# Splitting the packed bias and mask rows into an early and a late group, with the startup loads redistributed over two DMA queues

A Trainium2 kernel in raw Bass, reviewed for correctness before it was run.

## The reference

~~~python
import numpy as np
import jax
import jax.numpy as jnp
def _softmax(x, axis=-1):
    return jax.nn.softmax(x, axis=axis)
def _gelu(x):
    return jax.nn.gelu(x, approximate=True)
def _silu(x):
    return jax.nn.silu(x)
def _sigmoid(x):
    return jax.nn.sigmoid(x)
def _layernorm(x, axis=-1, eps=1e-05):
    m = jnp.mean(x, axis=axis, keepdims=True)
    v = jnp.var(x, axis=axis, keepdims=True)
    return (x - m) / jnp.sqrt(v + eps)
def _scatter_add(tgt, idx, src, axis=0):
    return tgt.at[idx].add(src)
def _segment_sum(src, seg, n):
    return jax.ops.segment_sum(src, seg, n)
kernel_name = 'mk_xattn_seq_d2_seqx_r8_fb2a8a'
def setup_inputs(seed: int=0):
    np.random.seed(seed)
    _w = jnp.asarray
    def _rec_inputs():
        import jax
        import jax.numpy as jnp
        _rk = jax.random.key(seed)
        x = 7.22e-05 + 1 * jax.random.normal(jax.random.fold_in(_rk, 1), (128, 64, 128), jnp.float32)
        _lenS = 64 - jax.random.randint(jax.random.fold_in(_rk, 7), (128,), 0, max(1, 64 // 4) + 1, jnp.int32)
        _lenS2 = 64 - jax.random.randint(jax.random.fold_in(_rk, 8), (128,), 0, max(1, 64 // 4) + 1, jnp.int32)
        _ctx_1024P = jax.random.normal(jax.random.fold_in(_rk, 11), (128, 16, 128), jnp.float32)
        _ctx_1024c = jax.random.dirichlet(jax.random.fold_in(_rk, 511), 0.3 * jnp.ones((16,), jnp.float32), (128, 64))
        _ctx_1024t = jnp.einsum('bsk,bkd->bsd', _ctx_1024c, _ctx_1024P)
        _ctx_1024t = _ctx_1024t * jax.lax.rsqrt(jnp.mean(jnp.square(_ctx_1024t)) + 1e-12) * 0.953939
        ctx_1024 = 4.13588e-05 + 0.999923 * (_ctx_1024t + 0.3 * jax.random.normal(jax.random.fold_in(_rk, 611), (128, 64, 128), jnp.float32))
        _validS = jnp.arange(64)[None, :] < _lenS[:, None]
        _validS2 = jnp.arange(64)[None, :] < _lenS2[:, None]
        _causal = jnp.tril(jnp.ones((64, 64), dtype=bool))
        mask_BxS2_ik0 = jnp.where(jnp.broadcast_to(_validS2[:, :], (128, 64)), 0, 1).astype(jnp.int32)
        return (x, ctx_1024, mask_BxS2_ik0)
    x, ctx_1024, mask_BxS2_ik0 = _rec_inputs()
    def _L0_xattn_setup():
        import jax, jax.numpy as jnp
        import numpy as np
        H = 16
        EPS = 1e-05
        key = jax.random.key(seed)
        ks = jax.random.split(key, 12)
        B, S, D = (4, 256, 128)
        sc = 1.0 / np.sqrt(D)
        return {'queries': jax.random.normal(ks[0], (B, S, D), jnp.float32), 'keys': jax.random.normal(ks[1], (B, S, D), jnp.float32), 'values': jax.random.normal(ks[2], (B, S, D), jnp.float32), 'attention_mask': jax.random.randint(ks[3], (B, S), 0, 2, jnp.int32), 'Wq': jax.random.normal(ks[4], (D, D), jnp.float32) * sc, 'bq': jnp.zeros((D,), jnp.float32), 'Wk': jax.random.normal(ks[5], (D, D), jnp.float32) * sc, 'bk': jnp.zeros((D,), jnp.float32), 'Wv': jax.random.normal(ks[6], (D, D), jnp.float32) * sc, 'bv': jnp.zeros((D,), jnp.float32), 'gamma': jnp.ones((D,), jnp.float32), 'beta': jnp.zeros((D,), jnp.float32)}
    _L0_xattn_all = _L0_xattn_setup()
    _L0_xattn_in = {k: v for k, v in _L0_xattn_all.items() if k in ('Wq', 'bq', 'Wk', 'bk', 'Wv', 'bv', 'gamma', 'beta')}
    del _L0_xattn_all
    def _L1_xattn_setup():
        import jax, jax.numpy as jnp
        import numpy as np
        import math
        D_MODEL = 128
        NUM_HEADS = 16
        D_FF = 512
        EPS = 1e-05
        def _linear_params(key, fan_in, fan_out):
            k1, k2 = jax.random.split(key)
            bound = 1.0 / math.sqrt(fan_in)
            W = jax.random.uniform(k1, (fan_in, fan_out), jnp.float32, -bound, bound)
            b = jax.random.uniform(k2, (fan_out,), jnp.float32, -bound, bound)
            return (W, b)
        def _layernorm(x, g, b):
            mu = jnp.mean(x, axis=-1, keepdims=True)
            var = jnp.mean((x - mu) ** 2, axis=-1, keepdims=True)
            return (x - mu) * jax.lax.rsqrt(var + EPS) * g + b
        def _mha(q_in, kv_in, wq, bq, wk, bk, wv, bv, wo, bo):
            B, Sq, D = q_in.shape
            Skv = kv_in.shape[1]
            H, dk = (NUM_HEADS, D // NUM_HEADS)
            Q = (q_in @ wq + bq).reshape(B, Sq, H, dk).transpose(0, 2, 1, 3)
            K = (kv_in @ wk + bk).reshape(B, Skv, H, dk).transpose(0, 2, 1, 3)
            V = (kv_in @ wv + bv).reshape(B, Skv, H, dk).transpose(0, 2, 1, 3)
            scores = jnp.einsum('bhqd,bhkd->bhqk', Q, K) / math.sqrt(dk)
            probs = jax.nn.softmax(scores, axis=-1)
            attn = jnp.einsum('bhqk,bhkd->bhqd', probs, V)
            attn = attn.transpose(0, 2, 1, 3).reshape(B, Sq, D)
            return attn @ wo + bo
        key = jax.random.key(seed)
        keys = jax.random.split(key, 16)
        src = jax.random.normal(keys[0], (4, 256, D_MODEL), jnp.float32)
        tgt = jax.random.normal(keys[1], (4, 256, D_MODEL), jnp.float32)
        sa_wq, sa_bq = _linear_params(keys[2], D_MODEL, D_MODEL)
        sa_wk, sa_bk = _linear_params(keys[3], D_MODEL, D_MODEL)
        sa_wv, sa_bv = _linear_params(keys[4], D_MODEL, D_MODEL)
        sa_wo, sa_bo = _linear_params(keys[5], D_MODEL, D_MODEL)
        ca_wq, ca_bq = _linear_params(keys[6], D_MODEL, D_MODEL)
        ca_wk, ca_bk = _linear_params(keys[7], D_MODEL, D_MODEL)
        ca_wv, ca_bv = _linear_params(keys[8], D_MODEL, D_MODEL)
        ca_wo, ca_bo = _linear_params(keys[9], D_MODEL, D_MODEL)
        ff_w1, ff_b1 = _linear_params(keys[10], D_MODEL, D_FF)
        ff_w2, ff_b2 = _linear_params(keys[11], D_FF, D_MODEL)
        ones = jnp.ones((D_MODEL,), jnp.float32)
        zeros = jnp.zeros((D_MODEL,), jnp.float32)
        return dict(src=src, tgt=tgt, sa_wq=sa_wq, sa_bq=sa_bq, sa_wk=sa_wk, sa_bk=sa_bk, sa_wv=sa_wv, sa_bv=sa_bv, sa_wo=sa_wo, sa_bo=sa_bo, ca_wq=ca_wq, ca_bq=ca_bq, ca_wk=ca_wk, ca_bk=ca_bk, ca_wv=ca_wv, ca_bv=ca_bv, ca_wo=ca_wo, ca_bo=ca_bo, ff_w1=ff_w1, ff_b1=ff_b1, ff_w2=ff_w2, ff_b2=ff_b2, ln1_g=ones, ln1_b=zeros, ln2_g=ones, ln2_b=zeros, ln3_g=ones, ln3_b=zeros)
    _L1_xattn_all = _L1_xattn_setup()
    _L1_xattn_in = {k: v for k, v in _L1_xattn_all.items() if k in ('sa_wq', 'sa_bq', 'sa_wk', 'sa_bk', 'sa_wv', 'sa_bv', 'sa_wo', 'sa_bo', 'ca_wq', 'ca_bq', 'ca_wk', 'ca_bk', 'ca_wv', 'ca_bv', 'ca_wo', 'ca_bo', 'ff_w1', 'ff_b1', 'ff_w2', 'ff_b2', 'ln1_g', 'ln1_b', 'ln2_g', 'ln2_b', 'ln3_g', 'ln3_b')}
    del _L1_xattn_all
    return {'x': x, 'ctx_1024': ctx_1024, 'mask_BxS2_ik0': mask_BxS2_ik0, 'L0_xattn_Wq': _L0_xattn_in['Wq'], 'L0_xattn_bq': _L0_xattn_in['bq'], 'L0_xattn_Wk': _L0_xattn_in['Wk'], 'L0_xattn_bk': _L0_xattn_in['bk'], 'L0_xattn_Wv': _L0_xattn_in['Wv'], 'L0_xattn_bv': _L0_xattn_in['bv'], 'L0_xattn_gamma': _L0_xattn_in['gamma'], 'L0_xattn_beta': _L0_xattn_in['beta'], 'L1_xattn_sa_wq': _L1_xattn_in['sa_wq'], 'L1_xattn_sa_bq': _L1_xattn_in['sa_bq'], 'L1_xattn_sa_wk': _L1_xattn_in['sa_wk'], 'L1_xattn_sa_bk': _L1_xattn_in['sa_bk'], 'L1_xattn_sa_wv': _L1_xattn_in['sa_wv'], 'L1_xattn_sa_bv': _L1_xattn_in['sa_bv'], 'L1_xattn_sa_wo': _L1_xattn_in['sa_wo'], 'L1_xattn_sa_bo': _L1_xattn_in['sa_bo'], 'L1_xattn_ca_wq': _L1_xattn_in['ca_wq'], 'L1_xattn_ca_bq': _L1_xattn_in['ca_bq'], 'L1_xattn_ca_wk': _L1_xattn_in['ca_wk'], 'L1_xattn_ca_bk': _L1_xattn_in['ca_bk'], 'L1_xattn_ca_wv': _L1_xattn_in['ca_wv'], 'L1_xattn_ca_bv': _L1_xattn_in['ca_bv'], 'L1_xattn_ca_wo': _L1_xattn_in['ca_wo'], 'L1_xattn_ca_bo': _L1_xattn_in['ca_bo'], 'L1_xattn_ff_w1': _L1_xattn_in['ff_w1'], 'L1_xattn_ff_b1': _L1_xattn_in['ff_b1'], 'L1_xattn_ff_w2': _L1_xattn_in['ff_w2'], 'L1_xattn_ff_b2': _L1_xattn_in['ff_b2'], 'L1_xattn_ln1_g': _L1_xattn_in['ln1_g'], 'L1_xattn_ln1_b': _L1_xattn_in['ln1_b'], 'L1_xattn_ln2_g': _L1_xattn_in['ln2_g'], 'L1_xattn_ln2_b': _L1_xattn_in['ln2_b'], 'L1_xattn_ln3_g': _L1_xattn_in['ln3_g'], 'L1_xattn_ln3_b': _L1_xattn_in['ln3_b']}
def reference(x, ctx_1024, mask_BxS2_ik0, L0_xattn_Wq, L0_xattn_bq, L0_xattn_Wk, L0_xattn_bk, L0_xattn_Wv, L0_xattn_bv, L0_xattn_gamma, L0_xattn_beta, L1_xattn_sa_wq, L1_xattn_sa_bq, L1_xattn_sa_wk, L1_xattn_sa_bk, L1_xattn_sa_wv, L1_xattn_sa_bv, L1_xattn_sa_wo, L1_xattn_sa_bo, L1_xattn_ca_wq, L1_xattn_ca_bq, L1_xattn_ca_wk, L1_xattn_ca_bk, L1_xattn_ca_wv, L1_xattn_ca_bv, L1_xattn_ca_wo, L1_xattn_ca_bo, L1_xattn_ff_w1, L1_xattn_ff_b1, L1_xattn_ff_w2, L1_xattn_ff_b2, L1_xattn_ln1_g, L1_xattn_ln1_b, L1_xattn_ln2_g, L1_xattn_ln2_b, L1_xattn_ln3_g, L1_xattn_ln3_b):
    import jax
    import jax.numpy as jnp
    def _L0_xattn_ref(queries, keys, values, attention_mask, Wq, bq, Wk, bk, Wv, bv, gamma, beta):
        import jax, jax.numpy as jnp
        import numpy as np
        H = 16
        EPS = 1e-05
        B, S, D = queries.shape
        dh = D // H
        q = jax.nn.relu(jnp.einsum('bsd,de->bse', queries, Wq) + bq)
        k = jax.nn.relu(jnp.einsum('bsd,de->bse', keys, Wk) + bk)
        v = jax.nn.relu(jnp.einsum('bsd,de->bse', values, Wv) + bv)
        q_ = q.reshape(B, S, H, dh).transpose(0, 2, 1, 3)
        k_ = k.reshape(B, S, H, dh).transpose(0, 2, 1, 3)
        v_ = v.reshape(B, S, H, dh).transpose(0, 2, 1, 3)
        scores = jnp.einsum('bhqd,bhkd->bhqk', q_, k_) / jnp.sqrt(jnp.float32(dh))
        m = attention_mask[:, None, :, None].astype(bool)
        scores = jnp.where(m, scores, jnp.float32(1e-09))
        a = jax.nn.softmax(scores, axis=-1)
        o = jnp.einsum('bhqk,bhkd->bhqd', a, v_)
        o = o.transpose(0, 2, 1, 3).reshape(B, S, D)
        x = o + queries
        mu = jnp.mean(x, axis=-1, keepdims=True)
        var = jnp.mean(jnp.square(x - mu), axis=-1, keepdims=True)
        return (x - mu) * jax.lax.rsqrt(var + EPS) * gamma + beta
    def _L1_xattn_ref(src, tgt, sa_wq, sa_bq, sa_wk, sa_bk, sa_wv, sa_bv, sa_wo, sa_bo, ca_wq, ca_bq, ca_wk, ca_bk, ca_wv, ca_bv, ca_wo, ca_bo, ff_w1, ff_b1, ff_w2, ff_b2, ln1_g, ln1_b, ln2_g, ln2_b, ln3_g, ln3_b):
        import jax, jax.numpy as jnp
        import numpy as np
        import math
        D_MODEL = 128
        NUM_HEADS = 16
        D_FF = 512
        EPS = 1e-05
        def _linear_params(key, fan_in, fan_out):
            k1, k2 = jax.random.split(key)
            bound = 1.0 / math.sqrt(fan_in)
            W = jax.random.uniform(k1, (fan_in, fan_out), jnp.float32, -bound, bound)
            b = jax.random.uniform(k2, (fan_out,), jnp.float32, -bound, bound)
            return (W, b)
        def _layernorm(x, g, b):
            mu = jnp.mean(x, axis=-1, keepdims=True)
            var = jnp.mean((x - mu) ** 2, axis=-1, keepdims=True)
            return (x - mu) * jax.lax.rsqrt(var + EPS) * g + b
        def _mha(q_in, kv_in, wq, bq, wk, bk, wv, bv, wo, bo):
            B, Sq, D = q_in.shape
            Skv = kv_in.shape[1]
            H, dk = (NUM_HEADS, D // NUM_HEADS)
            Q = (q_in @ wq + bq).reshape(B, Sq, H, dk).transpose(0, 2, 1, 3)
            K = (kv_in @ wk + bk).reshape(B, Skv, H, dk).transpose(0, 2, 1, 3)
            V = (kv_in @ wv + bv).reshape(B, Skv, H, dk).transpose(0, 2, 1, 3)
            scores = jnp.einsum('bhqd,bhkd->bhqk', Q, K) / math.sqrt(dk)
            probs = jax.nn.softmax(scores, axis=-1)
            attn = jnp.einsum('bhqk,bhkd->bhqd', probs, V)
            attn = attn.transpose(0, 2, 1, 3).reshape(B, Sq, D)
            return attn @ wo + bo
        sa = _mha(tgt, tgt, sa_wq, sa_bq, sa_wk, sa_bk, sa_wv, sa_bv, sa_wo, sa_bo)
        x = _layernorm(tgt + sa, ln1_g, ln1_b)
        ca = _mha(x, src, ca_wq, ca_bq, ca_wk, ca_bk, ca_wv, ca_bv, ca_wo, ca_bo)
        x = _layernorm(x + ca, ln2_g, ln2_b)
        ff = jax.nn.relu(x @ ff_w1 + ff_b1) @ ff_w2 + ff_b2
        x = _layernorm(x + ff, ln3_g, ln3_b)
        return x
    x = _L0_xattn_ref(x, ctx_1024, ctx_1024, mask_BxS2_ik0, L0_xattn_Wq, L0_xattn_bq, L0_xattn_Wk, L0_xattn_bk, L0_xattn_Wv, L0_xattn_bv, L0_xattn_gamma, L0_xattn_beta)
    x = _L1_xattn_ref(ctx_1024, x, L1_xattn_sa_wq, L1_xattn_sa_bq, L1_xattn_sa_wk, L1_xattn_sa_bk, L1_xattn_sa_wv, L1_xattn_sa_bv, L1_xattn_sa_wo, L1_xattn_sa_bo, L1_xattn_ca_wq, L1_xattn_ca_bq, L1_xattn_ca_wk, L1_xattn_ca_bk, L1_xattn_ca_wv, L1_xattn_ca_bv, L1_xattn_ca_wo, L1_xattn_ca_bo, L1_xattn_ff_w1, L1_xattn_ff_b1, L1_xattn_ff_w2, L1_xattn_ff_b2, L1_xattn_ln1_g, L1_xattn_ln1_b, L1_xattn_ln2_g, L1_xattn_ln2_b, L1_xattn_ln3_g, L1_xattn_ln3_b)
    return x
_drawn_inputs = setup_inputs
def setup_inputs(seed=0):
    import zlib
    import numpy as np
    out = dict(_drawn_inputs(seed))
    spreads = {'L0_xattn_bq': (0.0, 2.0),
     'L0_xattn_bk': (0.0, 0.8),
     'L0_xattn_bv': (0.0, 0.1),
     'L0_xattn_gamma': (1.0, 0.2),
     'L0_xattn_beta': (0.0, 0.1),
     'L1_xattn_ln1_g': (1.0, 0.2),
     'L1_xattn_ln1_b': (0.0, 0.1),
     'L1_xattn_ln2_g': (1.0, 0.2),
     'L1_xattn_ln2_b': (0.0, 0.1),
     'L1_xattn_ln3_g': (1.0, 0.2),
     'L1_xattn_ln3_b': (0.0, 0.1)}
    factors = {'L0_xattn_Wq': 2.942,
     'L1_xattn_sa_wq': 3.47,
     'L1_xattn_sa_bq': 8.0,
     'L1_xattn_sa_wk': 3.411,
     'L1_xattn_sa_bk': 64.0,
     'L1_xattn_ca_bq': 31.816,
     'L1_xattn_ca_bk': 64.0,
     'L1_xattn_ff_b1': 3.054}
    for name, (base, spread) in spreads.items():
        noise = np.random.default_rng([zlib.crc32(name.encode()), seed]).standard_normal(out[name].shape)
        drawn = base * np.exp(spread * noise) if base else spread * noise
        out[name] = jnp.asarray(drawn.astype(out[name].dtype))
    for name, factor in factors.items():
        out[name] = (out[name] * factor).astype(out[name].dtype)
    return out
~~~

## The kernel before

This version passed the check below.

Parts that the change does not touch are left out, as marked.

~~~python
from contextlib import ExitStack
import numpy as np
import concourse.bass as bass
from concourse import mybir
F32 = mybir.dt.float32
ALU = mybir.AluOpType
ACT = mybir.ActivationFunctionType
AX = mybir.AxisListType
B, S, D, H, FF = 128, 64, 128, 16, 512
DH = D // H
P = 128
TILES = B * S // P
LAYERS = 3
G = LAYERS * TILES
HALF = H // 2
PAIRS = HALF // 2
VC = 2 * DH
EPS = 1e-5
SCALE = float(1.0 / np.sqrt(np.float32(DH)))
SLOTS = 4
FCH = FF // P
PAIR_SLOTS = SLOTS // 2
GROUP = 4
GROUPS = TILES // GROUP
SELF, CROSS = 1, 2
ROWS = TILES + LAYERS + LAYERS + (LAYERS - 1) + FCH
class At:
    def __init__(self, n, stride, r=None):
        self.n, self.stride, self.r = n, stride, r
    def __add__(self, k):
        return At(self.n + k, self.stride, self.r)
    def __sub__(self, k):
        return At(self.n - k, self.stride, self.r)
    def value(self, k=0):
        return self.n + k if self.r is None else self.r * self.stride + (self.n + k)
    def rounds(self, k=0):
        n = (self.n - k) // self.stride
        return 16 * n if self.r is None else self.r * 16 + 16 * n
    @property
    def pair(self):
        return self.n // 2 % PAIR_SLOTS
    def scaled(self, factor, k=0):
        n = self.n * factor + k
        return n if self.r is None else self.r * (self.stride * factor) + n
    @property
    def layer(self):
        return self.n // TILES
    @property
    def slot(self):
        return self.n % SLOTS
    @property
    def par(self):
        return self.n % 2
def due(count):
    return not isinstance(count, int) or count >= 1
def walk_tiles(eng, step, start, stop):
    for n in range(start, 2 * SLOTS):
        step(At(n, SLOTS))
    for layer in range(LAYERS):
        first, last = layer * TILES + 2 * SLOTS, (layer + 1) * TILES - 2 * SLOTS
        with eng.Fori(0, (last - first) // SLOTS) as r:
            for k in range(SLOTS):
                step(At(first + k, SLOTS, r))
        end = stop if layer == LAYERS - 1 else (layer + 1) * TILES + 2 * SLOTS
        for n in range(last, end):
            step(At(n, SLOTS))
def walk_groups(eng, step, start, stop):
    for n in range(start, 4):
        step(At(n, 2))
    with eng.Fori(0, (GROUPS - 8) // 2) as r:
        for k in range(2):
            step(At(4 + k, 2, r))
    for n in range(GROUPS - 4, stop):
        step(At(n, 2))
def exists(g):
    return 0 <= g.n < G
def group_exists(j):
    return 0 <= j.n < GROUPS
def build(nc, a, out):
    ctx = ExitStack()
    with ctx:
        def sb(name, shape, dt=F32):
            return ctx.enter_context(nc.sbuf_tensor(name, shape, dt))
        def bank(name):
            return ctx.enter_context(nc.psum_tensor(name, [P, 512], F32))
        def sem(name):
            return ctx.enter_context(nc.semaphore(name))
        ident = sb("ident", [P, P])
        head_mask = sb("head_mask", [P, 2, HALF])
        own_head = sb("own_head", [P, HALF])
        neg_half = sb("neg_half", [P, GROUP])
        w_q = sb("w_q", [P, LAYERS, D])
        w_k = sb("w_k", [P, LAYERS, D])
        w_v = sb("w_v", [P, LAYERS, D])
        w_o = sb("w_o", [P, LAYERS, D])
        small_rows = sb("small_rows", [ROWS, P])
        small_cols = sb("small_cols", [P, ROWS])
        b_v_wide = sb("b_v_wide", [P, LAYERS - 1, P])
        neg_b_v = sb("neg_b_v", [P, H // 2, DH])
        b_o = sb("b_o", [P, LAYERS, D])
        ln_g = sb("ln_g", [P, LAYERS + 1, D])
        ln_b = sb("ln_b", [P, LAYERS + 1, D])
        w_1 = sb("w_1", [P, FF])
        w_2 = sb("w_2", [P, FCH, D])
        b_2 = sb("b_2", [P, D])
        mask_i = sb("mask_i", [TILES, P], mybir.dt.int32)
        row_scale = sb("row_scale", [P, TILES])
        state = sb("state", [P, TILES, D])
        cT = sb("cT", [P, TILES, P])
        x_in = sb("x_in", [P, SLOTS, D])
        c_in = sb("c_in", [P, SLOTS, D])
        xcT = sb("xcT", [P, SLOTS, 2, P])
        QT = sb("QT", [P, SLOTS, 2, P])
        KT = sb("KT", [P, SLOTS, P])
# ... lines 115 to 119 left out
        PT = sb("PT", [P, 2, 2, PAIRS, P])
        OT = sb("OT", [P, 2, 2, P])
# ... lines 122 to 133 left out
        f_inT = sb("f_inT", [P, 2, GROUP * P])
        hidT = sb("hidT", [P, 2, FCH, GROUP * P])
        f_bias = sb("f_bias", [P, 2, GROUP, D])
        f_z = sb("f_z", [P, 2, GROUP, D])
# ... lines 138 to 144 left out
        proj_bank = bank("proj_bank")
        score_bank = [bank("score_bank0"), bank("score_bank1")]
        pt_bank = [bank("pt_bank0"), bank("pt_bank1")]
        ot_bank = bank("ot_bank")
        tail_bank = bank("tail_bank")
        loaded = sem("loaded")
        w_o_loaded = sem("w_o_loaded")
        first_norm_loaded = sem("first_norm_loaded")
        loaded_late = sem("loaded_late")
        consts_zero = sem("consts_zero")
        consts_band = sem("consts_band")
        consts_set = sem("consts_set")
        rows_loaded = sem("rows_loaded")
        mask_cast = sem("mask_cast")
        rows_turned = sem("rows_turned")
        cols_ready = sem("cols_ready")
        b_v_spread = sem("b_v_spread")
        b_v_projected = sem("b_v_projected")
        b_o_ready = sem("b_o_ready")
        neg_b_v_set = sem("neg_b_v_set")
        q_zeroed = sem("q_zeroed")
        v_zeroed = sem("v_zeroed")
        v_ones = sem("v_ones")
        x_loaded = [sem(f"x_loaded{s}") for s in range(PAIR_SLOTS)]
        c_loaded = [sem(f"c_loaded{s}") for s in range(PAIR_SLOTS)]
        state_loaded = [sem(f"state_loaded{s}") for s in range(PAIR_SLOTS)]
        cT_saved = [sem(f"cT_saved{s}") for s in range(PAIR_SLOTS)]
        cT_loaded = [sem(f"cT_loaded{s}") for s in range(PAIR_SLOTS)]
        in_transposed = sem("in_transposed")
        in_copied = sem("in_copied")
        projected = sem("projected")
        k_ready = sem("k_ready")
        q_ready = sem("q_ready")
        v_ready = sem("v_ready")
# ... lines 179 to 206 left out
        f_copied = sem("f_copied")
        hid_done = [sem(f"hid_done{c}") for c in range(FCH)]
        hid_ready = [sem(f"hid_ready{c}") for c in range(FCH)]
        f_y_done = sem("f_y_done")
        f_biased = sem("f_biased")
# ... lines 212 to 220 left out
        def tiles_of(t):
            return t.rearrange("(t p) d -> t p d", p=P)
        x_t, c_t, out_t = tiles_of(a["x"]), tiles_of(a["ctx_1024"]), tiles_of(out)
        def tiles_at(t, i, count):
            return t[i:i + count].rearrange("t p d -> p t d") if isinstance(i, int) else \
                t[bass.ds(i, count)].rearrange("t p d -> p t d")
        def state_at(i, count):
            return state[:, i:i + count, :] if isinstance(i, int) else state[:, bass.ds(i, count), :]
        def state_tile(g):
            return state_at(g.value(-g.layer * TILES), 1).rearrange("p t d -> p (t d)")
        def cT_at(i, count):
            return cT[:, i:i + count, :] if isinstance(i, int) else cT[:, bass.ds(i, count), :]
        def row(v):
            return v.rearrange("(a n) -> a n", a=1).to_broadcast([P, v.shape[0]])
        L1 = "L1_xattn_"
        kinds = ["L0_xattn_W", L1 + "sa_w", L1 + "ca_w"]
        biases = ["L0_xattn_b", L1 + "sa_b", L1 + "ca_b"]
        b_rows = [a[biases[n] + "k"] for n in range(LAYERS)] + [a[biases[n] + "q"] for n in range(LAYERS)] + \
            [a[biases[n] + "v"] for n in range(1, LAYERS)]
        b_k, b_q, b_v, b_1 = [small_cols[:, TILES + n:] for n in (0, LAYERS, 2 * LAYERS, 3 * LAYERS - 1)]
        small = [(mask_i[:, :], a["mask_BxS2_ik0"].rearrange("(t b) s -> t (b s)", b=P // S)),
                 (small_rows[ROWS - FCH:ROWS, :], a[L1 + "ff_b1"].rearrange("(c p) -> c p", p=P))]
        small += [(small_rows[TILES + n:TILES + n + 1, :], v.rearrange("(a n) -> a n", a=1))
                  for n, v in enumerate(b_rows)]
        first_layer = [(w_k[:, 0, :], a[kinds[0] + "k"]), (w_q[:, 0, :], a[kinds[0] + "q"]),
                       (w_v[:, 0, :], a[kinds[0] + "v"]), (b_o[:, 0, :], row(a[biases[0] + "v"]))]
        out_projections, late = [], []
        for n in range(1, LAYERS):
            out_projections += [(w_o[:, n, :], a[kinds[n] + "o"]), (b_o[:, n, :], row(a[biases[n] + "o"]))]
        for n, (g, b) in enumerate([("L0_xattn_gamma", "L0_xattn_beta")] +
                                   [(L1 + f"ln{i}_g", L1 + f"ln{i}_b") for i in (1, 2, 3)]):
            late += [(ln_g[:, n, :], row(a[g])), (ln_b[:, n, :], row(a[b]))]
        for n in range(1, LAYERS):
            late += [(w_k[:, n, :], a[kinds[n] + "k"]), (w_q[:, n, :], a[kinds[n] + "q"]),
                     (w_v[:, n, :], a[kinds[n] + "v"])]
        first_norm, late = late[:2], late[2:]
        late += [(w_1[:, :], a[L1 + "ff_w1"]),
                 (w_2[:, :, :], a[L1 + "ff_w2"].rearrange("(c p) n -> p c n", p=P)),
                 (b_2[:, :], row(a[L1 + "ff_b2"]))]
        LOADED, LOADED_LATE, ROWS_LOADED = 16 * len(first_layer), 16 * len(late), 16 * len(small)
        W_O_LOADED = 16 * len(out_projections)
        @block.sync
        def _(sp):
            def long_met(g):
                if g.r is not None:
                    sp.wait_ge(in_copied, 1)
            def load_pair(g):
                tile = g.value(-g.layer * TILES)
                slots = slice(2 * g.pair, 2 * g.pair + 2)
                long_met(g)
                if due(g.value(2 - SLOTS)):
                    sp.wait_ge(in_transposed, g.value(2 - SLOTS))
                if g.layer:
                    sp.dma_start(x_in[:, slots, :], state_at(tile, 2)).then_inc(x_loaded[g.pair], 16)
                else:
                    sp.dma_start(x_in[:, slots, :], tiles_at(x_t, tile, 2)).then_inc(x_loaded[g.pair], 16)
                    sp.dma_start(c_in[:, slots, :], tiles_at(c_t, tile, 2)).then_inc(c_loaded[g.pair], 16)
            def load_state(g):
                long_met(g)
                if due(g.value(2 - SLOTS)):
                    sp.wait_ge(res_biased, g.value(2 - SLOTS))
                sp.dma_start(state_at(g.value(), 2), tiles_at(x_t, g.value(), 2))\
                    .then_inc(state_loaded[g.pair], 16)
            def save_cT(g):
                long_met(g)
                sp.wait_ge(in_copied, g.value(2))
                sp.dma_start(cT_at(g.value(), 2), xcT[:, 2 * g.pair:2 * g.pair + 2, 1, :])\
                    .then_inc(cT_saved[g.pair], 16)
            def load_cT(g):
                long_met(g)
                for s in range(PAIR_SLOTS):
                    sp.wait_ge(cT_saved[s], 16 * TILES // SLOTS)
                sp.wait_ge(projected, g.value(2 - SLOTS))
                sp.dma_start(xcT[:, 2 * g.pair:2 * g.pair + 2, 1, :], cT_at(g.value(-CROSS * TILES), 2))\
                    .then_inc(cT_loaded[g.pair], 16)
            def step(i):
                if i.n % 2:
                    return
                if exists(i + 6):
                    load_pair(i + 6)
# ... lines 301 to 306 left out
            def load_group(j):
                sp.wait_ge(out_ready, G if j.n >= 4 else j.scaled(GROUP, (LAYERS - 1) * TILES + GROUP))
                if due(j.value(-1)):
                    sp.wait_ge(f_biased, j.value(-1))
                sp.dma_start(f_in[:, j.par, :, :], state_at(j.scaled(GROUP), GROUP))\
                    .then_inc(f_loaded[j.par], 16)
            def store_group(j):
                long_met(j)
                sp.wait_ge(f_out_ready, j.value(1))
                sp.dma_start(tiles_at(out_t, j.scaled(GROUP), GROUP), state_at(j.scaled(GROUP), GROUP))\
                    .then_inc(f_stored, 16)
            def group_step(j):
                if group_exists(j + 2):
                    load_group(j + 2)
                if group_exists(j - 2):
                    store_group(j - 2)
            load_pair(At(0, SLOTS))
            for dst, src in first_layer:
                sp.dma_start(dst, src).then_inc(loaded, 16)
            load_pair(At(2, SLOTS))
            load_state(At(0, SLOTS))
            for dst, src in out_projections:
                sp.dma_start(dst, src).then_inc(w_o_loaded, 16)
            for dst, src in first_norm:
                sp.dma_start(dst, src).then_inc(first_norm_loaded, 16)
            for n in range(-2, 3):
                step(At(n, SLOTS))
            for dst, src in late:
                sp.dma_start(dst, src).then_inc(loaded_late, 16)
            walk_tiles(sp, step, 3, G)
            walk_groups(sp, group_step, -2, GROUPS + 2)
            sp.wait_ge(f_stored, 16 * GROUPS)
        @block.tensor
        def _(pe):
            def transpose_inputs(g):
                if g.n % 2 == 0:
                    pe.wait_ge(x_loaded[g.pair], g.rounds(-SLOTS))
                    if g.layer == 0:
                        pe.wait_ge(c_loaded[g.pair], g.rounds(-SLOTS))
                if due(g.value()):
                    pe.wait_ge(in_copied, g.value())
                last = nc.tensor.transpose(in_bank[:, 0:P], x_in[:, g.slot, :], ident[:, :])
                if g.layer == 0:
                    last = nc.tensor.transpose(in_bank[:, P:2 * P], c_in[:, g.slot, :], ident[:, :])
                last.then_inc(in_transposed, 1)
            def project(g):
                kv = 0 if g.layer == SELF else 1
                if g.n == TILES:
                    pe.wait_ge(loaded_late, LOADED_LATE)
                if g.layer == CROSS and g.n % 2 == 0:
                    pe.wait_ge(cT_loaded[g.pair], g.rounds(-SLOTS + CROSS * TILES))
# ... lines 358 to 402 left out
            def transpose_back(g):
                pe.wait_ge(ot_copied, g.value(1))
                if g.n == 0:
                    pe.wait_ge(b_o_ready, LAYERS - 1)
                if g.n and (g - 1).layer == 0 and due(g.value()):
                    pe.wait_ge(tail_free, g.value())
# ... lines 409 to 414 left out
            def transpose_attn(g):
                pe.wait_ge(attn_ready, g.value(1 - TILES))
                nc.tensor.transpose(tail_bank[:, 2 * P:3 * P], attn[:, g.par, :, :], ident[:, :])\
                    .then_inc(attn_transposed, 1)
            def project_out(g):
                pe.wait_ge(attn_copied, g.value(1 - TILES))
                nc.tensor.matmul(tail_bank[:, 3 * P:4 * P], attnT[:, g.par, :], w_o[:, g.layer, :],
                                 start=True, stop=True).then_inc(y_done, 1)
            def step(i):
                if exists(i + 1):
                    score(i + 1, 0)
# ... lines 426 to 433 left out
                if exists(i + 3):
                    project(i + 3)
                if exists(i - 1) and (i - 1).layer:
                    transpose_attn(i - 1)
                if exists(i):
                    weigh_values(i, 0)
                if exists(i + 4):
                    transpose_inputs(i + 4)
                if exists(i - 1) and (i - 1).layer:
                    project_out(i - 1)
                if exists(i):
                    weigh_values(i, 1)
            def turn_rows():
                pe.wait_ge(mask_cast, 1)
                pe.wait_ge(rows_loaded, ROWS_LOADED)
                nc.tensor.transpose(tail_bank[:, 0:ROWS], small_rows[:, :], ident[0:ROWS, 0:ROWS])\
                    .then_inc(rows_turned, 1)
            def project_b_v():
                pe.wait_ge(w_o_loaded, W_O_LOADED)
                pe.wait_ge(cols_ready, 2)
                pe.wait_ge(b_v_spread, LAYERS - 1)
                for n in range(1, LAYERS):
                    nc.tensor.matmul(tail_bank[:, n * P:(n + 1) * P], b_v_wide[:, n - 1, :], w_o[:, n, :],
                                     start=True, stop=True).then_inc(b_v_projected, 1)
            pe.wait_ge(consts_set, 1)
            transpose_inputs(At(0, SLOTS))
            turn_rows()
            pe.wait_ge(loaded, LOADED)
            for n in range(-3, 1):
                step(At(n, SLOTS))
            project_b_v()
            walk_tiles(pe, step, 1, G)
            hid_bank = score_bank + pt_bank
            y_bank = [ot_bank, tail_bank]
            def transpose_group(j):
                pe.wait_ge(f_loaded[j.par], j.rounds(-2))
                if j.n:
                    pe.wait_ge(f_copied, j.value())
                else:
                    pe.wait_ge(in_copied, G)
                for t in range(GROUP):
                    last = nc.tensor.transpose(in_bank[:, t * P:(t + 1) * P], f_in[:, j.par, t, :],
                                               ident[:, :])
                last.then_inc(f_transposed, 1)
            def hidden(j):
                pe.wait_ge(f_copied, j.value(1))
                for c in range(FCH):
                    if j.n:
                        pe.wait_ge(hid_ready[c], j.value())
                    elif c < 2:
                        pe.wait_ge(shift_ready[c], G)
                    else:
                        pe.wait_ge(pt_copied[c - 2], G)
                    nc.tensor.matmul(hid_bank[c][:, :], w_1[:, c * P:(c + 1) * P], f_inT[:, j.par, :],
                                     start=True, stop=True).then_inc(hid_done[c], 1)
            def down(j):
                if j.n >= 2:
                    pe.wait_ge(f_z_ready, j.value(-1))
                elif j.n:
                    pe.wait_ge(z_ready, G)
                for c in range(FCH):
                    pe.wait_ge(hid_ready[c], j.value(1))
                for t in range(GROUP):
# ... lines 497 to 517 left out
        def _(act):
            def copy_inputs(g):
                n = 2 if g.layer == 0 else 1
                act.wait_ge(in_transposed, g.value(1))
                if due(g.value(1 - SLOTS)):
                    act.wait_ge(projected, g.value(1 - SLOTS))
                if g.layer == 0 and due(g.rounds()):
                    act.wait_ge(cT_saved[g.pair], g.rounds())
                nc.scalar.activation(xcT[:, g.slot, 0:n, :].rearrange("p n t -> p (n t)"),
                                     in_bank[:, 0:n * P], ACT.Copy).then_inc(in_copied, 1)
            def exponentials(g, h):
                if g.layer == 0:
                    act.wait_ge(cols_ready, 2)
                act.wait_ge(shift_ready[h], g.value(1))
                if due(g.value(-1)):
                    act.wait_ge(probs_transposed[h], g.value(-1))
                if g.layer:
                    scale = SCALE
                elif g.r is None:
                    scale = row_scale[:, g.n:g.n + 1]
                else:
                    scale = row_scale[:, bass.ds(g.value(), 1)]
                nc.scalar.activation(probs[:, g.par, h, :],
                                     shifted[:, g.par, h, :, :].rearrange("p h k -> p (h k)"),
                                     ACT.Exp, scale=scale).then_inc(exp_ready[h], 1)
            def take_projections(g):
                func = ACT.Relu if g.layer == 0 else ACT.Identity
                act.wait_ge(projected, g.value(1))
                if due(g.value(1 - SLOTS)):
                    act.wait_ge(k_spread, g.value(1 - SLOTS))
                nc.scalar.activation(KT[:, g.slot, :], proj_bank[:, P:2 * P], func,
                                     bias=b_k[:, g.layer:g.layer + 1]).then_inc(k_ready, 1)
                if due(g.value(1 - SLOTS)):
                    act.wait_ge(scored[1], g.value(1 - SLOTS))
                for h in range(2):
                    rows = slice(h * HALF * DH, (h + 1) * HALF * DH)
                    last = nc.scalar.activation(QT[rows, g.slot, h, :], proj_bank[rows, 0:P], func,
                                                bias=b_q[rows, g.layer:g.layer + 1])
                last.then_inc(q_ready, 1)
                if g.layer == 0:
                    return
                if due(g.value(1 - SLOTS)):
                    act.wait_ge(pv_done, g.value(1 - SLOTS))
                for e in range(2):
                    rows = slice(e * S, (e + 1) * S)
                    last = nc.scalar.activation(
                        Vx[rows, g.slot, :, :, e, 0:DH],
                        proj_bank[rows, 2 * P:3 * P].rearrange("p (b c d) -> p b c d", b=2, d=DH), func)
                last.then_inc(v_ready, 1)
            def copy_pt(g, h):
                act.wait_ge(probs_transposed[h], g.value(1))
                if due(g.value(-1)):
                    act.wait_ge(pv_done, g.value(-1))
                nc.scalar.activation(PT[:, g.par, h, :, :].rearrange("p c q -> p (c q)"),
                                     pt_bank[h][:, :], ACT.Copy).then_inc(pt_copied[h], 1)
            def copy_ot(g):
                act.wait_ge(pv_done, g.value(1))
                if due(g.value(-1)):
                    act.wait_ge(o_back, g.value(-1))
                nc.scalar.activation(OT[:, g.par, :, :].rearrange("p h q -> p (h q)"),
                                     ot_bank[:, 0:2 * P], ACT.Copy).then_inc(ot_copied, 1)
            def copy_attn(g):
                act.wait_ge(attn_transposed, g.value(1 - TILES))
                if due(g.value(-1 - TILES)):
                    act.wait_ge(y_done, g.value(-1 - TILES))
                nc.scalar.activation(attnT[:, g.par, :], tail_bank[:, 2 * P:3 * P], ACT.Copy)\
                    .then_inc(attn_copied, 1)
            def step(i):
                if exists(i):
                    copy_pt(i, 0)
                if exists(i + 1):
                    exponentials(i + 1, 0)
                if exists(i):
                    copy_pt(i, 1)
                if exists(i - 1) and (i - 1).layer:
                    copy_attn(i - 1)
                if exists(i + 3):
                    take_projections(i + 3)
                if exists(i + 4):
                    copy_inputs(i + 4)
                if exists(i + 1):
                    exponentials(i + 1, 1)
                if exists(i):
                    copy_ot(i)
            for dst, src in small:
                act.dma_start(dst, src).then_inc(rows_loaded, 16)
            act.wait_ge(q_zeroed, 1)
            act.wait_ge(v_ones, 2)
            copy_inputs(At(0, SLOTS))
            act.wait_ge(cols_ready, 2)
            walk_tiles(act, step, -3, G)
            hid_bank = score_bank + pt_bank
            def copy_group(j):
                act.wait_ge(f_transposed, j.value(1))
                if due(j.value(-1)):
                    act.wait_ge(hid_done[FCH - 1], j.value(-1))
                nc.scalar.activation(f_inT[:, j.par, :], in_bank[:, :], ACT.Copy).then_inc(f_copied, 1)
            def hidden(j):
                for c in range(0, FCH, 2):
                    act.wait_ge(hid_done[c], j.value(1))
                    if due(j.value(-1)):
                        act.wait_ge(f_y_done, j.value(-1))
                    nc.scalar.activation(hidT[:, j.par, c, :], hid_bank[c][:, :], ACT.Relu,
                                         bias=b_1[:, c:c + 1]).then_inc(hid_ready[c], 1)
            def group_step(j):
                if group_exists(j):
# ... lines 624 to 629 left out
            copy_group(At(1, 2))
            walk_groups(act, group_step, 1, GROUPS)
        @block.vector
        def _(dve):
            def maxima(g, h):
                dve.wait_ge(scored[h], g.value(1))
                nc.vector.tensor_reduce(row_max[:, g.par, h * HALF:(h + 1) * HALF],
                                        score_bank[h][:, :].rearrange("p (h k) -> p h k", k=S),
                                        AX.X, ALU.max).then_inc(max_ready[h], 1)
# ... lines 639 to 648 left out
            def invert(g):
                dve.wait_ge(o_back, g.value(1))
                nc.vector.reciprocal(inv_sum[:, g.par, :], tail_view()[:, :, DH]).then_inc(inv_ready, 1)
            def normalise(g):
                dve.wait_ge(inv_ready, g.value(1))
# ... lines 654 to 657 left out
                nc.vector.tensor_tensor(attn[:, g.par, :, :], tail_view()[:, :, 0:DH], inv, ALU.mult)\
                    .then_inc(attn_ready if g.layer else tail_free, 1)
            def residual(g):
                if due(g.value(1 - SLOTS)):
# ... lines 662 to 682 left out
            def moments(g):
                dve.wait_ge(z_ready, g.value(1))
                nc.vector.bn_stats(stats[:, :], z[:, g.slot, :]).then_inc(stats_ready, 1)
                dve.wait_ge(v_ones, 2)
                dve.wait_ge(stats_ready, g.value(1))
                nc.vector.bn_aggr(mean_var[:, g.slot, :], stats[:, :]).then_inc(mean_ready, 1)
                dve.wait_ge(mean_ready, g.value(1))
                nc.vector.tensor_scalar(var_eps[:, g.slot:g.slot + 1], mean_var[:, g.slot, 1:2], EPS, None,
                                        ALU.add).then_inc(var_ready, 1)
            def layer_norm(g):
                dve.wait_ge(rstd_ready, g.value(1))
                if due(g.value(1 - SLOTS)):
                    dve.wait_ge(gamma_done, g.value(1 - SLOTS))
                nc.vector.tensor_scalar(normed[:, g.slot, :], z[:, g.slot, :], mean_var[:, g.slot, 0:1],
                                        rstd[:, g.slot:g.slot + 1], ALU.subtract, ALU.mult)\
                    .then_inc(norm_ready, 1)
            def step(i):
                if exists(i + 1):
                    maxima(i + 1, 0)
# ... lines 702 to 712 left out
                    shift(i + 1, 1)
                if exists(i - 1):
                    residual(i - 1)
                if exists(i - 1):
                    moments(i - 1)
                if exists(i + 3) and (i + 3).layer == 0:
                    take_values(i + 3)
            nc.vector.memset(Vx[:, :, :, :, :, :].rearrange("p s b c e v -> p (s b c e v)"), 0.0)\
                .then_inc(v_zeroed, 1)
            nc.vector.memset(QT[:, :, :, :].rearrange("p s h t -> p (s h t)"), 0.0).then_inc(q_zeroed, 1)
            dve.wait_ge(v_zeroed, 1)
            for e in range(2):
                nc.vector.memset(Vx[e * S:(e + 1) * S, :, :, :, e, DH:DH + 1]
                                 .rearrange("p s b c v -> p (s b c v)"), 1.0).then_inc(v_ones, 1)
            dve.wait_ge(rows_loaded, ROWS_LOADED)
            nc.vector.tensor_copy(small_rows[0:TILES, :], mask_i[:, :]).then_inc(mask_cast, 1)
            dve.wait_ge(rows_turned, 1)
            nc.vector.tensor_scalar(row_scale[:, :], tail_bank[:, 0:TILES], 0.0, SCALE, ALU.not_equal,
                                    ALU.mult).then_inc(cols_ready, 1)
            nc.vector.tensor_copy(small_cols[:, TILES:ROWS], tail_bank[:, TILES:ROWS]).then_inc(cols_ready, 1)
            dve.wait_ge(cols_ready, 2)
            for n in range(LAYERS - 1):
                nc.vector.tensor_copy(b_v_wide[:, n, :], b_v[:, n:n + 1].to_broadcast([P, P]))\
                    .then_inc(b_v_spread, 1)
            dve.wait_ge(loaded, LOADED)
            for e in range(2):
                rows = slice(e * S, (e + 1) * S)
                heads = b_o[:, 0, :].rearrange("p (c e d) -> p e c d", e=2, d=DH)[rows, e, :, :]
                nc.vector.tensor_scalar(neg_b_v[rows, :, :], heads, -1.0, None, ALU.mult)\
                    .then_inc(neg_b_v_set, 1)
            dve.wait_ge(v_ones, 2)
            dve.wait_ge(neg_b_v_set, 2)
            for n in range(-3, 1):
                step(At(n, SLOTS))
            for n in range(1, LAYERS):
                dve.wait_ge(b_v_projected, LAYERS - 1)
                nc.vector.tensor_tensor(b_o[:, n, :], tail_bank[:, n * P:(n + 1) * P], b_o[:, n, :], ALU.add)\
                    .then_inc(b_o_ready, 1)
            walk_tiles(dve, step, 1, G)
            hid_bank = score_bank + pt_bank
            y_bank = [ot_bank, tail_bank]
            def hidden(j):
                for c in range(1, FCH, 2):
                    dve.wait_ge(hid_done[c], j.value(1))
                    if due(j.value(-1)):
                        dve.wait_ge(f_y_done, j.value(-1))
                    nc.vector.tensor_scalar(hidT[:, j.par, c, :], hid_bank[c][:, :], b_1[:, c:c + 1], 0.0,
                                            ALU.add, ALU.max).then_inc(hid_ready[c], 1)
            def group_norm(j):
                dve.wait_ge(f_y_done, j.value(1))
                dve.wait_ge(f_biased, j.value(1))
                if due(j.value(-1)):
                    dve.wait_ge(f_norm_ready, j.value(-1))
                nc.vector.tensor_tensor(f_z[:, j.par, :, :],
                                        y_bank[j.par][:, :].rearrange("p (t d) -> p t d", t=GROUP),
                                        f_bias[:, j.par, :, :], ALU.add).then_inc(f_z_ready, 1)
                dve.wait_ge(f_z_ready, j.value(1))
                for t in range(GROUP):
                    last = nc.vector.bn_stats(f_stats[:, t, :], f_z[:, j.par, t, :])
                last.then_inc(f_stats_ready, 1)
                dve.wait_ge(v_ones, 2)
                dve.wait_ge(f_stats_ready, j.value(1))
                for t in range(GROUP):
                    last = nc.vector.bn_aggr(f_mv[:, j.par, t, :], f_stats[:, t, :])
                last.then_inc(f_mean_ready, 1)
                dve.wait_ge(f_mean_ready, j.value(1))
                nc.vector.tensor_scalar(f_ve[:, j.par, :], f_mv[:, j.par, :, 1], EPS, None, ALU.add)\
                    .then_inc(f_var_ready, 1)
            def group_finish(j):
# ... lines 782 to 805 left out
        def _(pool):
            def spread_keys(g):
                pool.wait_ge(k_ready, g.value(1))
                if due(g.value(-1)):
                    pool.wait_ge(scored[1], g.value(-1))
# ... lines 811 to 831 left out
            def scale(g):
                if g.n == TILES:
                    pool.wait_ge(loaded_late, LOADED_LATE)
                pool.wait_ge(norm_ready, g.value(1))
                if due(g.value()):
# ... lines 837 to 841 left out
                nc.gpsimd.tensor_tensor(state_tile(g), scaled[:, :], ln_b[:, g.layer, :], ALU.add)\
                    .then_inc(out_ready, 1)
            def step(i):
                if exists(i - 2):
                    root(i - 2)
# ... lines 847 to 850 left out
                if exists(i - 3):
                    scale(i - 3)
            nc.gpsimd.memset(ident[:, :], 0.0).then_inc(consts_zero, 1)
            nc.gpsimd.memset(head_mask[:, :, :], 1.0).then_inc(consts_zero, 1)
            nc.gpsimd.memset(neg_half[:, :], -0.5).then_inc(consts_zero, 1)
# ... lines 856 to 868 left out
            pool.wait_ge(consts_set, 2)
            pool.wait_ge(loaded, LOADED)
            for n in range(-3, 3):
                step(At(n, SLOTS))
# ... lines 873 to 908 left out
def kernel(**inputs):
# ... lines 910 to 913 left out
    for name, value in inputs.items():
# ... lines 915 to 918 left out
        args[name] = nc.dram_tensor(name, v.shape, mybir.dt.from_np(v.dtype), kind="ExternalInput").ap()
    out = nc.dram_tensor("out", (B * S, D), F32, kind="ExternalOutput").ap()
# ... lines 921 to 924 left out
~~~

## The change

The startup path used to load every bias row and the mask before one PE transpose produced all per-partition bias columns. The new version loads and turns only what the first layer needs (the mask, `bk`, `bq`) up front. The later layers' biases and `ff_b1` go through a second small transpose between pipeline steps -1 and 0. The first value weights move to the ACT queue, so that the first tiles can start sooner.

~~~diff
--- before.py
+++ after.py
@@ -22,9 +22,10 @@
 PAIR_SLOTS = SLOTS // 2
 GROUP = 4
 GROUPS = TILES // GROUP
 SELF, CROSS = 1, 2
-ROWS = TILES + LAYERS + LAYERS + (LAYERS - 1) + FCH
+FIRST_ROWS = TILES + 2
+LATER_ROWS = 3 * (LAYERS - 1) + FCH
 class At:
     def __init__(self, n, stride, r=None):
         self.n, self.stride, self.r = n, stride, r
     def __add__(self, k):
@@ -92,10 +93,12 @@
         w_q = sb("w_q", [P, LAYERS, D])
         w_k = sb("w_k", [P, LAYERS, D])
         w_v = sb("w_v", [P, LAYERS, D])
         w_o = sb("w_o", [P, LAYERS, D])
-        small_rows = sb("small_rows", [ROWS, P])
-        small_cols = sb("small_cols", [P, ROWS])
+        first_rows = sb("first_rows", [FIRST_ROWS, P])
+        later_rows = sb("later_rows", [LATER_ROWS, P])
+        first_cols = sb("first_cols", [P, 2])
+        later_cols = sb("later_cols", [P, LATER_ROWS])
         b_v_wide = sb("b_v_wide", [P, LAYERS - 1, P])
         neg_b_v = sb("neg_b_v", [P, H // 2, DH])
         b_o = sb("b_o", [P, LAYERS, D])
         ln_g = sb("ln_g", [P, LAYERS + 1, D])
@@ -156,8 +159,11 @@
         consts_set = sem("consts_set")
         rows_loaded = sem("rows_loaded")
         mask_cast = sem("mask_cast")
         rows_turned = sem("rows_turned")
+        later_rows_loaded = sem("later_rows_loaded")
+        later_turned = sem("later_turned")
+        later_cols_ready = sem("later_cols_ready")
         cols_ready = sem("cols_ready")
         b_v_spread = sem("b_v_spread")
         b_v_projected = sem("b_v_projected")
         b_o_ready = sem("b_o_ready")
@@ -234,17 +240,25 @@
             return v.rearrange("(a n) -> a n", a=1).to_broadcast([P, v.shape[0]])
         L1 = "L1_xattn_"
         kinds = ["L0_xattn_W", L1 + "sa_w", L1 + "ca_w"]
         biases = ["L0_xattn_b", L1 + "sa_b", L1 + "ca_b"]
-        b_rows = [a[biases[n] + "k"] for n in range(LAYERS)] + [a[biases[n] + "q"] for n in range(LAYERS)] + \
-            [a[biases[n] + "v"] for n in range(1, LAYERS)]
-        b_k, b_q, b_v, b_1 = [small_cols[:, TILES + n:] for n in (0, LAYERS, 2 * LAYERS, 3 * LAYERS - 1)]
-        small = [(mask_i[:, :], a["mask_BxS2_ik0"].rearrange("(t b) s -> t (b s)", b=P // S)),
-                 (small_rows[ROWS - FCH:ROWS, :], a[L1 + "ff_b1"].rearrange("(c p) -> c p", p=P))]
-        small += [(small_rows[TILES + n:TILES + n + 1, :], v.rearrange("(a n) -> a n", a=1))
-                  for n, v in enumerate(b_rows)]
-        first_layer = [(w_k[:, 0, :], a[kinds[0] + "k"]), (w_q[:, 0, :], a[kinds[0] + "q"]),
-                       (w_v[:, 0, :], a[kinds[0] + "v"]), (b_o[:, 0, :], row(a[biases[0] + "v"]))]
+        first_rows_loads = [(first_rows[TILES:TILES + 1, :], a[biases[0] + "k"].rearrange("(a n) -> a n", a=1)),
+                            (first_rows[TILES + 1:TILES + 2, :],
+                             a[biases[0] + "q"].rearrange("(a n) -> a n", a=1)),
+                            (mask_i[:, :], a["mask_BxS2_ik0"].rearrange("(t b) s -> t (b s)", b=P // S))]
+        later_rows_loads = [(later_rows[m * (LAYERS - 1) + n - 1:m * (LAYERS - 1) + n, :],
+                             a[biases[n] + kind].rearrange("(a n) -> a n", a=1))
+                            for m, kind in enumerate("kqv") for n in range(1, LAYERS)]
+        later_rows_loads += [(later_rows[LATER_ROWS - FCH:LATER_ROWS, :],
+                              a[L1 + "ff_b1"].rearrange("(c p) -> c p", p=P))]
+        def b_k(layer):
+            return later_cols[:, layer - 1:layer] if layer else first_cols[:, 0:1]
+        def b_q(layer):
+            return later_cols[:, LAYERS - 2 + layer:LAYERS - 1 + layer] if layer else first_cols[:, 1:2]
+        b_v, b_1 = later_cols[:, 2 * (LAYERS - 1):], later_cols[:, 3 * (LAYERS - 1):]
+        sp_first = [(w_k[:, 0, :], a[kinds[0] + "k"]), (w_q[:, 0, :], a[kinds[0] + "q"]),
+                    (b_o[:, 0, :], row(a[biases[0] + "v"]))]
+        act_first = [(w_v[:, 0, :], a[kinds[0] + "v"])]
         out_projections, late = [], []
         for n in range(1, LAYERS):
             out_projections += [(w_o[:, n, :], a[kinds[n] + "o"]), (b_o[:, n, :], row(a[biases[n] + "o"]))]
         for n, (g, b) in enumerate([("L0_xattn_gamma", "L0_xattn_beta")] +
@@ -256,9 +270,11 @@
         first_norm, late = late[:2], late[2:]
         late += [(w_1[:, :], a[L1 + "ff_w1"]),
                  (w_2[:, :, :], a[L1 + "ff_w2"].rearrange("(c p) n -> p c n", p=P)),
                  (b_2[:, :], row(a[L1 + "ff_b2"]))]
-        LOADED, LOADED_LATE, ROWS_LOADED = 16 * len(first_layer), 16 * len(late), 16 * len(small)
+        LOADED, LOADED_LATE, ROWS_LOADED = 16 * len(sp_first + act_first), 16 * len(late), \
+            16 * len(first_rows_loads)
+        LATER_ROWS_LOADED = 16 * len(later_rows_loads)
         W_O_LOADED = 16 * len(out_projections)
         @block.sync
         def _(sp):
             def long_met(g):
@@ -320,12 +336,14 @@
                     load_group(j + 2)
                 if group_exists(j - 2):
                     store_group(j - 2)
             load_pair(At(0, SLOTS))
-            for dst, src in first_layer:
+            for dst, src in sp_first:
                 sp.dma_start(dst, src).then_inc(loaded, 16)
             load_pair(At(2, SLOTS))
             load_state(At(0, SLOTS))
+            for dst, src in later_rows_loads:
+                sp.dma_start(dst, src).then_inc(later_rows_loaded, 16)
             for dst, src in out_projections:
                 sp.dma_start(dst, src).then_inc(w_o_loaded, 16)
             for dst, src in first_norm:
                 sp.dma_start(dst, src).then_inc(first_norm_loaded, 16)
@@ -445,23 +463,31 @@
                     weigh_values(i, 1)
             def turn_rows():
                 pe.wait_ge(mask_cast, 1)
                 pe.wait_ge(rows_loaded, ROWS_LOADED)
-                nc.tensor.transpose(tail_bank[:, 0:ROWS], small_rows[:, :], ident[0:ROWS, 0:ROWS])\
+                nc.tensor.transpose(tail_bank[:, 0:FIRST_ROWS], first_rows[:, :],
+                                    ident[0:FIRST_ROWS, 0:FIRST_ROWS])\
                     .then_inc(rows_turned, 1)
+            def turn_later_rows():
+                pe.wait_ge(later_rows_loaded, LATER_ROWS_LOADED)
+                pe.wait_ge(cols_ready, 2)
+                nc.tensor.transpose(tail_bank[:, 0:LATER_ROWS], later_rows[:, :],
+                                    ident[0:LATER_ROWS, 0:LATER_ROWS]).then_inc(later_turned, 1)
             def project_b_v():
                 pe.wait_ge(w_o_loaded, W_O_LOADED)
-                pe.wait_ge(cols_ready, 2)
+                pe.wait_ge(later_cols_ready, 1)
                 pe.wait_ge(b_v_spread, LAYERS - 1)
                 for n in range(1, LAYERS):
                     nc.tensor.matmul(tail_bank[:, n * P:(n + 1) * P], b_v_wide[:, n - 1, :], w_o[:, n, :],
                                      start=True, stop=True).then_inc(b_v_projected, 1)
             pe.wait_ge(consts_set, 1)
             transpose_inputs(At(0, SLOTS))
             turn_rows()
             pe.wait_ge(loaded, LOADED)
-            for n in range(-3, 1):
+            for n in range(-3, 0):
                 step(At(n, SLOTS))
+            turn_later_rows()
+            step(At(0, SLOTS))
             project_b_v()
             walk_tiles(pe, step, 1, G)
             hid_bank = score_bank + pt_bank
             y_bank = [ot_bank, tail_bank]
@@ -540,20 +566,22 @@
                 nc.scalar.activation(probs[:, g.par, h, :],
                                      shifted[:, g.par, h, :, :].rearrange("p h k -> p (h k)"),
                                      ACT.Exp, scale=scale).then_inc(exp_ready[h], 1)
             def take_projections(g):
+                if g.n == TILES:
+                    act.wait_ge(later_cols_ready, 1)
                 func = ACT.Relu if g.layer == 0 else ACT.Identity
                 act.wait_ge(projected, g.value(1))
                 if due(g.value(1 - SLOTS)):
                     act.wait_ge(k_spread, g.value(1 - SLOTS))
                 nc.scalar.activation(KT[:, g.slot, :], proj_bank[:, P:2 * P], func,
-                                     bias=b_k[:, g.layer:g.layer + 1]).then_inc(k_ready, 1)
+                                     bias=b_k(g.layer)).then_inc(k_ready, 1)
                 if due(g.value(1 - SLOTS)):
                     act.wait_ge(scored[1], g.value(1 - SLOTS))
                 for h in range(2):
                     rows = slice(h * HALF * DH, (h + 1) * HALF * DH)
                     last = nc.scalar.activation(QT[rows, g.slot, h, :], proj_bank[rows, 0:P], func,
-                                                bias=b_q[rows, g.layer:g.layer + 1])
+                                                bias=b_q(g.layer)[rows, :])
                 last.then_inc(q_ready, 1)
                 if g.layer == 0:
                     return
                 if due(g.value(1 - SLOTS)):
@@ -598,10 +626,12 @@
                 if exists(i + 1):
                     exponentials(i + 1, 1)
                 if exists(i):
                     copy_ot(i)
-            for dst, src in small:
+            for dst, src in first_rows_loads:
                 act.dma_start(dst, src).then_inc(rows_loaded, 16)
+            for dst, src in act_first:
+                act.dma_start(dst, src).then_inc(loaded, 16)
             act.wait_ge(q_zeroed, 1)
             act.wait_ge(v_ones, 2)
             copy_inputs(At(0, SLOTS))
             act.wait_ge(cols_ready, 2)
@@ -724,27 +754,30 @@
             for e in range(2):
                 nc.vector.memset(Vx[e * S:(e + 1) * S, :, :, :, e, DH:DH + 1]
                                  .rearrange("p s b c v -> p (s b c v)"), 1.0).then_inc(v_ones, 1)
             dve.wait_ge(rows_loaded, ROWS_LOADED)
-            nc.vector.tensor_copy(small_rows[0:TILES, :], mask_i[:, :]).then_inc(mask_cast, 1)
+            nc.vector.tensor_copy(first_rows[0:TILES, :], mask_i[:, :]).then_inc(mask_cast, 1)
             dve.wait_ge(rows_turned, 1)
             nc.vector.tensor_scalar(row_scale[:, :], tail_bank[:, 0:TILES], 0.0, SCALE, ALU.not_equal,
                                     ALU.mult).then_inc(cols_ready, 1)
-            nc.vector.tensor_copy(small_cols[:, TILES:ROWS], tail_bank[:, TILES:ROWS]).then_inc(cols_ready, 1)
-            dve.wait_ge(cols_ready, 2)
-            for n in range(LAYERS - 1):
-                nc.vector.tensor_copy(b_v_wide[:, n, :], b_v[:, n:n + 1].to_broadcast([P, P]))\
-                    .then_inc(b_v_spread, 1)
+            nc.vector.tensor_copy(first_cols[:, :], tail_bank[:, TILES:FIRST_ROWS]).then_inc(cols_ready, 1)
             dve.wait_ge(loaded, LOADED)
             for e in range(2):
                 rows = slice(e * S, (e + 1) * S)
                 heads = b_o[:, 0, :].rearrange("p (c e d) -> p e c d", e=2, d=DH)[rows, e, :, :]
                 nc.vector.tensor_scalar(neg_b_v[rows, :, :], heads, -1.0, None, ALU.mult)\
                     .then_inc(neg_b_v_set, 1)
             dve.wait_ge(v_ones, 2)
             dve.wait_ge(neg_b_v_set, 2)
-            for n in range(-3, 1):
+            for n in range(-3, 0):
                 step(At(n, SLOTS))
+            dve.wait_ge(later_turned, 1)
+            nc.vector.tensor_copy(later_cols[:, :], tail_bank[:, 0:LATER_ROWS]).then_inc(later_cols_ready, 1)
+            dve.wait_ge(later_cols_ready, 1)
+            for n in range(LAYERS - 1):
+                nc.vector.tensor_copy(b_v_wide[:, n, :], b_v[:, n:n + 1].to_broadcast([P, P]))\
+                    .then_inc(b_v_spread, 1)
+            step(At(0, SLOTS))
             for n in range(1, LAYERS):
                 dve.wait_ge(b_v_projected, LAYERS - 1)
                 nc.vector.tensor_tensor(b_o[:, n, :], tail_bank[:, n * P:(n + 1) * P], b_o[:, n, :], ALU.add)\
                     .then_inc(b_o_ready, 1)
~~~

## The check

The check is the build for the chip, then a run in the instruction-level simulator with its race detector on. The run must end, and the outputs must be finite and agree with the reference within bounds. The ways it can end:

A. it passes
B. a data race: two accesses to the same memory (SBUF, PSUM or DRAM) that nothing orders, a PSUM bank conflict among them
C. a semaphore race: a wait that different increments can meet, or an increment or clear that is not ordered with a wait and can change what the wait sees
D. deadlock or hang: instructions wait on each other for ever, whether the build finds the cycle, the simulator stops, or the run times out
E. NaN or inf turns up in an output or on the way
F. wrong values: finite, but they differ from the reference by more than the check allows
G. a read of memory that was never written or still holds another tile's data, or an access out of bounds
H. the build refuses the kernel: no space, an operand or instruction that the hardware rules do not allow, or a check of the builder such as low-precision accumulation
I. the chip stops the program with an error

## The review, before the run

**Row and column layout.** `FIRST_ROWS` is 66 and `LATER_ROWS` is 3·2+4 = 10. The comprehension `m * (LAYERS - 1) + n - 1` puts k at rows 0–1, q at 2–3 and v at 4–5; `ff_b1` fills 6–9.
- `b_k(1), b_k(2)` read columns 0 and 1.
- `b_q(layer)` starts at `LAYERS - 2 + layer`, which gives columns 2 and 3.
- `b_v` starts at 4 and `b_1` at 6.
- For layer 0, `first_cols` 0 and 1 match rows `TILES` (k) and `TILES + 1` (q).

All agree. Every row is written before its transpose, so no NaN can enter.

**DMA counts.**
- `LOADED` = 16·4: three from SP, one from ACT. The visible waits ask for the full 64, so no subset of the two queues can satisfy one.
- `ROWS_LOADED` = 48, from three ACT DMAs.
- `LATER_ROWS_LOADED` = 112, from seven SP DMAs.

The seven SP DMAs sit after `load_pair(At(2, SLOTS))`, whose guard value is 0 and so not due, and after `load_state(At(0, SLOTS))`, whose guard is -2. Nothing blocks them.

**`tail_bank`, which deserves the least trust.** Its startup accesses are:
1. `turn_rows` writes columns 0:66. DVE reads them after `rows_turned` and raises `cols_ready` twice.
2. `turn_later_rows` overwrites 0:10 after `pe.wait_ge(cols_ready, 2)`, so both DVE reads are finished.
3. DVE reads 0:10 after `dve.wait_ge(later_turned, 1)`.
4. `project_b_v` writes 128:384 of the same bank. It now waits for `later_cols_ready` as well as `b_v_spread`, so PE cannot meet the DVE read in that bank.
5. DVE reads the products after `b_v_projected` reaches 2. `transpose_back` for tile 0 waits for `b_o_ready` at 2.

Steps -3 to 0 have no tile `i - 1`, so attention transposes, output projections and copies from the bank do not occur there. `transpose_back(0)` needs `ot_copied`, which ACT raises at the end of its step 0, and it is in PE's step 1, so it comes after `project_b_v`. The Trainium skill's PSUM page requires ordering by bank, not address; each PE/DVE pair above has it.

**Deadlock.** DVE now blocks on `later_turned` before its step 0, so PE must finish step -1 without DVE's step 0.
- PE's step -1 scores tile 0, projects tile 2 and transposes input 3.
- Those need the projections of tiles 0 and 1 taken, and `in_copied` at 3, all of which ACT and DVE supply by their step -2, and `k_spread` at 1, which Pool supplies in its step -2.
- DVE's own step -1 consumes the scores and projection that PE issues before `turn_later_rows`.
- PE's step 0 then needs `shift_ready` and values from DVE's step -1, already issued.
- DVE spreads `b_v_wide` before its step 0, and PE wants it after its own step 0.

There is no cycle. DVE and PE both run -3 to -1, then 0, then walk from 1; no step is lost or doubled.

**`later_cols` readers.** DVE waits for its own `later_cols_ready` before the broadcast copies, which also covers `b_1` in its `hidden`. ACT first needs a later bias in `take_projections` at tile 64. That is i = 61, which is unrolled, since the layer 0 loop covers 8–55 and static steps run 56–71. The branch `if g.n == TILES` is therefore taken exactly once, and it orders ACT's later `b_1` reads too.

**Removed DVE wait.** `dve.wait_ge(cols_ready, 2)` guarded DVE's read of the `b_v` columns, now guarded by `later_cols_ready`. ACT still waits for `cols_ready` before using `first_cols` and `row_scale`.

**Operands and space.** The transposes are [66,128] and [10,128] against matching identity corners, fp32 into one bank. `b_q(g.layer)[rows, :]` is a [64,1] bias on the same partitions as its input. SBUF grows by roughly 250 bytes per partition against an estimated total near 186 KiB. Three semaphores are added.

**Numerics.** The same values reach the same instructions; only staging differs.

The remaining doubt lies in omitted code, such as a leftover use of a removed name.

A 92%, B 2%, C 1%, D 2%, E 0.5%, F 1%, G 0.5%, H 1%, I 0%

Forecast: A

## The result

The version passed the check.

## Why

The run passed, and each risky place below is held by a line of code, or by unchanged code that the earlier passing version also used.

**`tail_bank` at startup.** The one shared transpose became two, both starting at column 0.
- PE may overwrite columns 0:10 only after `pe.wait_ge(cols_ready, 2)`. Those two increments come from the two DVE reads of the first transpose.
- DVE copies the later columns after `dve.wait_ge(later_turned, 1)`.
- PE writes 128:384 in `project_b_v` after `pe.wait_ge(later_cols_ready, 1)`, so the copy out of the same bank has finished. `b_v_spread` implies this too, because DVE waits for its own copy before spreading.

Dropping the `later_turned` wait would let DVE copy columns that still hold the first transpose, or read the bank during the PE write.

**Place of the new transpose.** On DVE the order is step -1, the wait on `later_turned`, then step 0. On PE it is step -1, `turn_later_rows`, step 0, `project_b_v`. PE's steps -3 to -1 need nothing from DVE's step 0, so the wait ends.

Moving `turn_later_rows` behind PE's step 0 would have been a small slip with a large effect:
- ACT's step 0 runs `exponentials(i + 1, 0)` between the two `copy_pt` calls. For tile 1 it waits for `shift_ready[0]` at 2, which DVE gives in step 0.
- PE's `weigh_values(i, 1)` needs the second `copy_pt` of tile 0.
- DVE would stand before step 0 waiting for PE, PE inside step 0 waiting for ACT, and ACT in step 0 waiting for DVE.

That variant is not run. Parts of `shift` and `weigh_values` are left out, so their waits are read from the data flow.

**Loads split over two queues.** `loaded` now receives three DMAs from SP and one from ACT. `LOADED = 16 * len(sp_first + act_first)` gives 64, which no three of the four can reach. Counting only `sp_first` would give 48, which could be met before `w_v` landed (not run). The row counts are 48 from three DMAs and 112 from seven.

**Column offsets.** The later rows are k at 0–1, q at 2–3, v at 4–5 and `ff_b1` at 6–9. `b_k`, `b_q`, `b_v` and `b_1` read exactly these. An offset wrong by one that stays inside the tensor can give finite wrong values and no error.

**Later biases on ACT.** `if g.n == TILES:` guards the first use. The layer 0 loop covers 8–55 and static steps cover 56–71, so tile 64 is reached at i = 61 in unrolled code. The branch is emitted once, before ACT's later uses of `later_cols`, `b_1` included.

**Same-engine read on DVE.** The spread reads what the previous DVE copy wrote. `dve.wait_ge(later_cols_ready, 1)` orders it. The Trainium skill's VectorE page says program order alone does not make such a read safe.

The evidence does not settle whether startup became faster, since no times are shown. Nor does it show which of the waits are needed: `cols_ready` in `turn_later_rows` may already follow from the chain through ACT's own wait and the key path.

## On a chip

The Trainium skill's DMA page says that DMAs issued from different engines share the same 16 DMA engines and that splitting them saves only issue time, so the gain from moving `w_v` to the ACT queue is open. Nothing shown is a chip run, so values and timing on hardware are not settled.

## The review in hindsight

The forecast was right. The deciding step was the order of PE and DVE around `later_turned`: the review saw that DVE now blocks before its step 0 and checked that PE can finish step -1 without it. Listing every startup access to `tail_bank` with its semaphore closed the other main suspicion. The loop arithmetic for tile 64 was also worked out, not assumed.

One step in the deadlock check was incomplete. The review wrote "PE's step 0 then needs `shift_ready` and values from DVE's step -1, already issued". PE's step 0 also depends on DVE's step 0 through ACT: `exponentials(i + 1, 0)` stands between the two `copy_pt` calls and waits for `shift_ready[0]` at 2. This does no harm here, because `turn_later_rows` comes before PE's step 0 and DVE can go on. It is, however, the reason why, with DVE's wait before its step 0, the transpose cannot stand after PE's step 0, and the review's list would not have caught a placement one step later.

## What to carry to other kernels

When a one-time handshake is inserted into a software pipeline, write down its position in every engine's step order and follow dependencies through third engines too, because an engine's in-order steps can join two that look independent. When one staged load is split in two, recompute each semaphore total over all issuing queues and each column offset against the new row order. When a scratch PSUM bank is reused, list every write and read of it in time and name the wait between each pair on different engines.
